# A change to a kernel

A Trainium2 kernel in raw Bass. Each change is traced through the code before it is run; then its result is given, and at the end why.

## The inputs

From the reference program:

~~~python
kernel_name = 'mk_macaron_d2_jaxref_r8_a08d59'
~~~

The reference program's inputs, by name, type and shape:

~~~text
L0_attn_x: float32 [8, 256, 256]
L0_attn_W_in: float32 [1024, 256]
L0_attn_conv_w: float32 [512, 4]
L0_attn_conv_b: float32 [512]
L0_attn_Wx: float32 [160, 512]
L0_attn_dt_ln_w: float32 [128]
L0_attn_b_ln_w: float32 [16]
L0_attn_c_ln_w: float32 [16]
L0_attn_Wdt: float32 [512, 128]
L0_attn_dt_bias: float32 [512]
L0_attn_A: float32 [512, 16]
L0_attn_D: float32 [512]
L0_attn_Wout: float32 [256, 512]
L0_ffn_gate_w: float32 [16, 256]
L0_ffn_w13: float32 [16, 352, 256]
L0_ffn_w2: float32 [16, 256, 176]
L0_ffn_sw13: float32 [704, 256]
L0_ffn_sw2: float32 [256, 352]
L1_attn_Wq: float32 [256, 256]
L1_attn_bq: float32 [256]
L1_attn_Wk: float32 [256, 256]
L1_attn_bk: float32 [256]
L1_attn_Wv: float32 [256, 256]
L1_attn_bv: float32 [256]
L1_attn_Wo: float32 [256, 256]
L1_attn_bo: float32 [256]
L1_ffn_SU_ug: float32 [256]
L1_ffn_SU_dp: float32 [1024]
L1_ffn_Wscale_ug: float32 [2048]
L1_ffn_Wscale_dp: float32 [256]
L1_ffn_W_up: float32 [1024, 256]
L1_ffn_W_gate: float32 [1024, 256]
L1_ffn_W_down: float32 [256, 1024]
~~~

## The kernel

This version passes the check below. Parts that the changes do not touch are left out, as marked.

~~~python
from contextlib import ExitStack
import numpy as np
import concourse.bass as bass
from concourse import mybir
F32 = mybir.dt.float32
F32R = mybir.dt.float32r
ALU = mybir.AluOpType
ACT = mybir.ActivationFunctionType
AX_X = mybir.AxisListType.X
P = 128
BATCH, SEQ, HID = 8, 256, 256
TOK = BATCH * SEQ
TILES = TOK // P
CHUNK = 512
NCH = TOK // CHUNK
KB = HID // P
EPS = 1e-5
NEXP, TOPK, EINT = 16, 6, 176
# ... lines 19 to 24 left out
IN, NST, KCONV, RANK = 512, 16, 4, 128
# ... lines 26 to 29 left out
class Sem:
    def __init__(self, k, name, per=0, credit=0, passes=0, total=0):
        self.per, self.key = per, k.kind + name
        key = self.key
        if key in k.used:
            self.sem, self.base = k.used[key]
        else:
            self.sem, self.base = k.ctx.enter_context(k.nc.semaphore(key)), credit
            if credit:
                k.credits.append(self)
        k.used[key] = self.sem, self.base + (total or passes * per)
    def at(self, count, it=0):
        v = it * self.per + (count + self.base)
        assert not isinstance(v, int) or v > 0, (self.key, count, it)
        return v
class Kern:
# ... lines 46 to 56 left out
        self.ident = self.keep("ident", [P, P])
# ... lines 58 to 62 left out
        self.half = self.keep("minus_half", [P, 16])
# ... lines 64 to 79 left out
    def at(self, name, shape, dt, off):
        return self.nc.alloc_sbuf_tensor_at(name, list(shape), dt, offset=off)
    def keep(self, name, shape, dt=F32):
        t = self.at(name, shape, dt, self.base)
        self.base += -(-4 * int(np.prod(shape[1:])) // 32) * 32
        return t
class Arena:
    def __init__(self, k, tag):
        self.k, self.tag, self.off = k, tag, k.arena
    def new(self, name, shape, dt=F32, over=None):
        off = self.off if over is None else over
        t = self.k.at(self.tag + name, shape, dt, off)
        end = off + -(-4 * int(np.prod(shape[1:])) // 32) * 32
        if over is None:
            self.off = end
        return t
def expert_rows(tile):
    at = tile * P
# ... lines 98 to 114 left out
class Tail:
# ... lines 116 to 171 left out
    def bank(self, p=1):
# ... lines 173 to 219 left out
    def act(self, e, c, slot):
        k, p = self.k, slot // 2
        if slot in (0, 2) and c < self.by_act:
            e.wait_ge(self.s_rs.sem, self.s_rs.at(p + 1, c))
            for j in range(2):
                m = e.activation(k.xst[:, p, j, :], k.X[:, c * 4 + 2 * p + j, :], ACT.Identity,
                                 bias=k.nm[:, p, j:j + 1], scale=k.rs[:, p, j:j + 1])
            m.then_inc(self.s_xs.sem, 1)
        if slot in (1, 3) and not self.last:
            e.wait_ge(self.s_fw.sem, self.s_fw.at(p + 1, c))
            e.activation(k.xH[:, :, bass.ds(c * CHUNK + p * 256, 256)],
                         self.bank(p).rearrange("p (k t) -> p k t", k=KB), ACT.Copy).then_inc(self.s_xH.sem, 1)
        if slot == 4:
            self.keep_logits(e, c, self.bank())
        if slot == 5:
            self.exps(e, c)
        if slot == 6:
            self.gates_hi(e, c, self.bank())
# ... lines 238 to 261 left out
    def keep_logits(self, e, c, bank):
        e.wait_ge(self.r_lgT.sem, self.r_lgT.at(1, c))
        e.activation(self.k.lgT[:], bank[0:2 * NEXP, :], ACT.Copy).then_inc(self.r_lgTs.sem, 1)
# ... lines 265 to 268 left out
    def gates_hi(self, e, c, bank):
        e.wait_ge(self.r_cT.sem, self.r_cT.at(1, c))
        e.activation(self.k.gate[:, bass.ds(c * CHUNK, CHUNK)], bank[0:NEXP, :], ACT.Copy).then_inc(self.r_cH.sem, 1)
    def choose(self, e, c, bank, part=None):
# ... lines 273 to 282 left out
        if part in (None, 0):
            over = red.unsqueeze(2).broadcast_to([P, t, NEXP])
# ... lines 285 to 287 left out
            step(e.tensor_tensor(lg, logits, over, ALU.subtract), wait=(part is None))
        if part == 0:
            return
        if part in (None, 1):
# ... lines 292 to 298 left out
            for j in range(t):
                if j == 0:
                    k.own(e)
                step(e.match_replace(rest[:, j, :], mx[:, j, :], ex[:, j, :], 0.0), wait=(part is None and j == t - 1))
# ... lines 303 to 329 left out
    def pool(self, e, c, slot):
        if slot in (0, 2) and not self.last:
            k, p = self.k, slot // 2
            e.wait_ge(self.s_ag.sem, self.s_ag.at(2 * p + 2, c))
            k.own(e)
            e.tensor_scalar(k.rs[:, p, :], k.mv[:, p, :, 1], EPS, None, ALU.add).then_inc(self.s_ve.sem, 1)
            e.wait_ge(self.s_ve.sem, self.s_ve.at(p + 1, c))
            if c < self.by_act:
                e.tensor_tensor(k.rs[:, p, :], k.rs[:, p, :], k.half[:, 0:2], ALU.pow).then_inc(self.s_pw.sem, 1)
                e.wait_ge(self.s_pw.sem, self.s_pw.at(2 * p + 1, c))
                e.tensor_tensor(k.nm[:, p, :], k.mv[:, p, :, 0], k.rs[:, p, :], ALU.mult).then_inc(self.s_pw.sem, 1)
                e.wait_ge(self.s_pw.sem, self.s_pw.at(2 * p + 2, c))
                e.tensor_scalar(k.nm[:, p, :], k.nm[:, p, :], -1.0, None, ALU.mult).then_inc(self.s_rs.sem, 1)
            else:
                e.tensor_tensor(k.rs[:, p, :], k.rs[:, p, :], k.half[:, 0:2], ALU.pow).then_inc(self.s_rs.sem, 1)
# ... lines 345 to 352 left out
    def stats(self, e, c, p):
        if self.last:
            return
        k = self.k
        if not self.entry:
            e.wait_ge(self.s_add.sem, self.s_add.at(p + 1, c))
        for j in range(2):
            if j == 0:
                k.own(e)
            e.bn_stats(k.st6[:, p, j, :], k.X[:, c * 4 + 2 * p + j, :]).then_inc(self.s_st.sem, 1)
        for j in range(2):
            e.wait_ge(self.s_st.sem, self.s_st.at(2 * p + j + 1, c))
            k.own(e)
            e.bn_aggr(k.mv[:, p, j, :], k.st6[:, p, j, :]).then_inc(self.s_ag.sem, 1)
# ... lines 367 to 375 left out
    def low(self, e, c, p):
        if self.last:
            return
        k = self.k
        e.wait_ge(self.s_xH.sem, self.s_xH.at(p + 1, c))
        cols = bass.ds(c * CHUNK + p * 256, 256)
        e.tensor_tensor(k.xL[:, :, cols], self.bank(p).rearrange("p (k t) -> p k t", k=KB),
                        k.xH[:, :, cols].bitcast(F32), ALU.subtract).then_inc(self.s_xL.sem, 1)
# ... lines 384 to 398 left out
class Glu:
# ... lines 400 to 412 left out
    def __init__(self, k, tag, sizes, pack, gates, before, tail, handed=False):
        self.prev = self.next = self.opening = self.beside = None
        self.handed, self.hands, self.guest, self.lends, self.led = handed, False, False, False, False
        tail.spare = True
# ... lines 417 to 419 left out
        self.before, self.tail = before, tail
        k.kind = "glu_"
        self.steps = [(g, c, t) for g, n in enumerate(sizes) for c in range(NCH) for t in range(n)]
        self.index = {at: j for j, at in enumerate(self.steps)}
# ... lines 424 to 506 left out
        at, cols = i % self.PIECES, slice(c * CHUNK, (c + 1) * CHUNK)
# ... lines 508 to 536 left out
    def pool(self, e):
        for c in range(1 if self.guest else NCH - 1 if self.handed else NCH, NCH):
            for slot in (0, 2):
                self.before.pool(e, c, slot)
        for c in range(NCH - 1 if self.hands or self.lends else NCH):
            for slot in (0, 2):
                self.tail.pool(e, c, slot)
    def gu(self, e, j):
# ... lines 545 to 553 left out
        for half in range(2):
# ... lines 555 to 558 left out
            m.then_inc((self.s_gu if half else self.s_gs).sem, 1)
# ... lines 560 to 613 left out
    def split_hi(self, e, n):
# ... lines 615 to 620 left out
        e.activation(self.wH[t][:], self.raw[:, r, :], ACT.Copy).then_inc(self.s_wH.sem, 1)
# ... lines 622 to 632 left out
    def scalar(self, e):
# ... lines 634 to 636 left out
        for j in range(self.N):
# ... lines 638 to 648 left out
            e.activation(self.hH[:, b, :], self.hb[:, b, :], ACT.Copy).then_inc(self.s_hH.sem, 1)
# ... lines 650 to 656 left out
            elif self.hands and j == self.N - 2:
# ... lines 658 to 660 left out
        elif not (self.hands or self.lends):
            self.tail.final(self.tail.act, e, self.next and self.next.lead_act)
    def take(self, e, n):
# ... lines 664 to 669 left out
        for p in range(2):
            if by_half and p == 0:
                e.wait_ge(self.s_half.sem, self.s_half.at(1))
            elif by_half:
# ... lines 674 to 680 left out
    def vector(self, e):
# ... lines 682 to 685 left out
        for j in range(self.N):
            b, (g, c, t) = j % 2, self.place(j)
            if j in self.gated:
                i = self.gated.index(j)
# ... lines 690 to 711 left out
            if tt == 4:
                tail.low(e, tc, 0)
# ... lines 714 to 722 left out
            if tt in (1, 2):
                tail.stats(e, tc, tt - 1)
            if tt == 4:
                tail.low(e, tc, 1)
            if self.beside:
                self.beside.beside_dve(e, j)
            elif self.hands and j == self.N - 2:
# ... lines 730 to 733 left out
        elif not (self.hands or self.lends):
            self.tail.final(self.tail.dve, e, self.next and self.next.lead_dve)
class Entry:
# ... lines 737 to 743 left out
        self.k, self.x, self.tail, self.prep, self.moe = k, x, tail, prep, moe
# ... lines 745 to 753 left out
    def pe(self, e, j):
        t, ps = self.tail, self.k.psum
# ... lines 756 to 760 left out
        if j in self.LOGITS:
# ... lines 762 to 765 left out
            elif c:
# ... lines 767 to 778 left out
    def act(self, e, j):
        t, ps = self.tail, self.k.psum
        if j + 2 < self.PAIRS:
            t.home = ps[:, 7, :]
            t.act(e, (j + 2) // 2, 2 * (j % 2) + 1)
        t.home = None
        if j in self.GATES:
            t.gates_hi(e, self.GATES[j], self.bank(self.GATES[j]))
        if j in self.LOGITS:
            t.keep_logits(e, self.LOGITS[j], self.bank(self.LOGITS[j]))
        if j - 1 in self.TURN:
            t.exps(e, self.TURN[j - 1])
# ... lines 791 to 793 left out
    def vector(self, e):
        t = self.tail
        for q in range(2):
            t.add(e, 0, q)
            t.stats(e, 0, q)
# ... lines 799 to 801 left out
        t.stats(e, 1, 0)
        t.low(e, 0, 0)
        self.moe.split_lo(e, 0)
        t.low(e, 0, 1)
        t.add(e, 1, 1)
        t.stats(e, 1, 1)
        t.norm(e, 1, 0)
        self.moe.split_lo(e, 1)
    def dve(self, e, j):
        t = self.tail
        if j + 2 < self.PAIRS:
            t.home = self.k.psum[:, 7, :]
            t.low(e, (j + 2) // 2, j % 2)
            t.home = None
    def dve_late(self, e, j):
# ... lines 817 to 819 left out
        if j + 4 < self.PAIRS:
            t.add(e, (j + 4) // 2, j % 2)
            t.stats(e, (j + 4) // 2, j % 2)
        for part in range(3):
            if j - part in self.TURN:
                c = self.TURN[j - part]
                t.choose(e, c, self.bank(c), part)
# ... lines 827 to 830 left out
    def pool(self, e):
        for q in range(self.PAIRS):
            self.tail.pool(e, q // 2, 2 * (q % 2))
class Reentry(Entry):
    BLOCKS = SCALES = {}
    def __init__(self, tail, moe):
        self.k, self.tail, self.moe = tail.k, tail, moe
    def pe(self, e, j):
# ... lines 839 to 841 left out
        elif j + 2 < self.PAIRS:
# ... lines 843 to 846 left out
    def act(self, e, j):
        if j == 0:
            for p in range(2):
                self.tail.act(e, 1, 2 * p)
        super().act(e, j)
class Scan:
# ... lines 853 to 859 stand in the diff
    ENDS = (7, 4)
    NORM = (RANK, 2 * NST)
    JOBS = {0: ("dt2", 0), 1: ("dt3", 0), 2: ("out0", -1, 0), 3: ("out0", -1, 1), 4: ("v0", 1, 0), 5: ("v0", 1, 1), 6: ("v1", 1, 0),
            7: ("v1", 1, 1), 8: ("h2", 1), 9: ("h3", 1), 10: ("out1", -1, 0), 11: ("out1", -1, 1), 12: ("v2", 1, 0), 13: ("v2", 1, 1),
            14: ("v3", 1, 0), 15: ("v3", 1, 1), 16: ("xp0", 1, 0), 17: ("xp0", 1, 1), 18: ("ms0", 1),
            20: ("dt0", 1), 21: ("dt1", 1), 22: ("xp1", 1, 0), 23: ("xp1", 1, 1), 24: ("ms1", 1),
            25: ("g2", 0), 26: ("g3", 0), 27: ("g0", 1), 29: ("h0", 2), 30: ("h1", 2), 31: ("g1", 1)}
    START = {2: ("h0", 1), 3: ("h1", 1), 10: ("g0", 0), 11: ("g1", 0)}
# ... lines 868 to 873 stand in the diff
        self.s_hin, self.s_hp = Sem(k, "hin"), Sem(k, "hp")
        self.s_cv, self.s_u = Sem(k, "cv"), Sem(k, "u")
        self.s_gin, self.s_sg = Sem(k, "gin"), Sem(k, "sg")
        self.s_xp, self.s_sq, self.s_xw = Sem(k, "xp"), Sem(k, "sq"), Sem(k, "xw")
        self.s_ms, self.s_ln, self.s_rt, self.s_nm = Sem(k, "ms"), Sem(k, "ln"), Sem(k, "rt"), Sem(k, "nm")
# ... lines 879 to 882 left out
        self.s_t, self.s_lost = Sem(k, "t"), Sem(k, "lost")
        self.s_delta, self.s_dtu, self.s_Du = Sem(k, "delta"), Sem(k, "dtu"), Sem(k, "Du")
# ... lines 885 to 891 stand in the diff
            it = self.job(q)
            if it and it[2] != 1:
                self.prior[it[0:2]], last = last, it[0:2]
        self.prior["out0", NCH - 1], self.prior["out1", NCH - 1] = last, None
        a = Arena(k, tag)
        new = a.new
        W = KB * 2 * IN
        self.sq = [new(f"squares{i}", [n, CHUNK]) for i, n in enumerate(self.NORM)]
        self.wt = [new(f"weighted{i}", [n, CHUNK]) for i, n in enumerate(self.NORM)]
# ... lines 901 to 906 left out
        self.st = [new(f"state{i}", [P, 2, CHUNK]) for i in range(self.NBUF)]
        self.bc = new("BC", [P, 2, CHUNK], F32R)
        assert a.off <= k.arena + Glu.MOE_END
        a.off = k.arena + Glu.MOE_END
        at = a.off
        self.raw = new("w_raw", [P, W])
# ... lines 913 to 918 stand in the diff
        self.cw, self.cb = new("conv_w", [P, IB, KCONV]), new("conv_b", [P, IB])
        self.lnw = [new("dt_ln", [P, 1]), new("bc_ln", [2 * NST, 1])]
        self.mean = [new("mean_ts", [P, P]), new("mean_bc", [2 * NST, 2 * NST])]
# ... lines 922 to 927 stand in the diff
        self.yg = acc.new("gated", [P, IB, CHUNK])
        self.ax, self.t = acc.new("exp", [P, 2, CHUNK]), acc.new("lost", [P, 2, CHUNK])
# ... lines 930 to 936 left out
    def unit(q):
        c, r = divmod(q, 2 * NST)
        return c, r // NST, r % NST
    def job(self, q):
        c, r = divmod(q, self.UNITS)
        name, ahead, *half = self.JOBS.get(r, (None, 0))
        if c == NCH - 1 and r in self.LAST:
            name, ahead, *half = self.LAST[r]
        if c == 0 and r in self.START:
            name, ahead, *half = self.START[r]
        part = half[0] if half else None
        return (name, c + ahead, part) if name and 0 <= c + ahead < NCH else None
    def freed(self, e):
        e.wait_ge(self.s_o.sem, self.s_o.at(4 * NCH))
    def spent(self, e):
# ... lines 952 to 958 stand in the diff
        e.wait_ge(self.s_Du.sem, self.s_Du.at(4 * NCH - 2))
# ... lines 960 to 967 left out
    def sync(self, e):
        for q in range(self.N):
            c, h, n = self.unit(q)
            if q == self.N - self.UNITS + 12 and self.next:
                self.emptied(e)
                self.next.first(e)
            if q % self.UNITS == 0:
                e.wait_ge(self.s_nm.sem, self.s_nm.at(2 * c + 2))
                e.dma_start(self.table[c], self.wt[1][0:NST, :]).then_inc(self.s_kept.sem, 16)
# ... lines 977 to 984 left out
    def early(self, e):
# ... lines 986 to 1002 left out
        for m in range(IB):
            e.wait_ge(self.prev.s_hL.sem, self.prev.s_hL.at(step + 1))
            step += 1
            for tap in range(KCONV):
                e.tensor_scalar(self.taps[:, m, tap, :], self.k.ident[:], self.cw[:, m, tap:tap + 1], None,
                                ALU.mult).then_inc(self.s_diag.sem, 1)
        for m in range(IB):
            e.tensor_scalar(self.Dd[:, m, :], self.k.ident[:], self.D[:, m:m + 1], None,
                            ALU.mult).then_inc(self.s_diag.sem, 1)
    def pool(self, e):
        def inputs(q):
            c, h, n = self.unit(q)
            if n == 0:
                e.wait_ge(self.s_dtu.sem, self.s_dtu.at(2 * c + h + 1))
# ... lines 1017 to 1024 stand in the diff
        for slot in (0, 2):
# ... lines 1026 to 1028 left out
        for q in range(self.N):
            c, r = divmod(q, self.UNITS)
# ... lines 1031 to 1036 left out
            if r in (6, 8, 9, 11):
                (self.lose, self.lost, self.step, self.times_u)[(6, 8, 9, 11).index(r)](e, c, 1)
            if r in (24, 25, 26, 28) and c + 1 < NCH:
                (self.lose, self.lost, self.step, self.times_u)[(24, 25, 26, 28).index(r)](e, c + 1, 0)
            if r == 29 and c + 1 < NCH:
                e.wait_ge(self.s_m.sem, self.s_m.at(q + 4))
                self.rows_lo(e, c + 1)
# ... lines 1044 to 1051 stand in the diff
    def normed(self, e, c, i):
        e.wait_ge(self.s_rt.sem, self.s_rt.at(2 * c + i + 1))
        e.wait_ge(self.s_xw.sem, self.s_xw.at(2 * c + i + 1))
        e.tensor_tensor(self.wt[i][:], self.wt[i][:], self.sq[i][:], ALU.mult).then_inc(self.s_nm.sem, 1)
# ... lines 1056 to 1069 left out
    def times_u(self, e, c, h):
# ... lines 1071 to 1073 left out
        if c:
            e.wait_ge(self.s_m.sem, self.s_m.at(self.UNITS * (c - 1) + NST * (h + 1)))
        e.tensor_tensor(self.dtu[:, m, :], self.delta[:, m, :], self.pair(c, h), ALU.mult).then_inc(self.s_dtu.sem, 1)
    def rows_lo(self, e, c):
        e.wait_ge(self.s_bH.sem, self.s_bH.at(c + 1))
        e.tensor_tensor(self.bc[32:32 + 2 * NST, c % 2, :], self.wt[1][:], self.bc[0:2 * NST, c % 2, :].bitcast(F32),
# ... lines 1080 to 1092 left out
    def vacant(self, e, prior):
        if prior is None:
            return
        name, c = prior
        i = int(name[-1]) if name[-1].isdigit() else 0
        if name == "b0":
            e.wait_ge(self.s_m.sem, self.s_m.at(1))
        elif name[0] == "h":
            e.wait_ge(self.s_hp.sem, self.s_hp.at(4 * c + i + 1))
        elif name[0] == "v":
            e.wait_ge(self.s_u.sem, self.s_u.at(4 * c + i + 1))
        elif name[0] == "g":
            e.wait_ge(self.s_sg.sem, self.s_sg.at(4 * c + i + 1))
        elif name[0:2] == "xp":
            e.wait_ge(self.s_xw.sem, self.s_xw.at(2 * c + i + 1))
        elif name[0:2] == "ms":
            e.wait_ge(self.s_ln.sem, self.s_ln.at(2 * c + i + 1))
        elif name[0:2] == "dt":
            e.wait_ge(self.s_relu.sem, self.s_relu.at(4 * c + i + 1))
        elif name[0:3] == "out":
# ... lines 1113 to 1118 stand in the diff
            cols = slice(c * CHUNK, (c + 1) * CHUNK)
            self.before.ready(e, c)
# ... lines 1121 to 1125 left out
        def conv(c, m, bank, part):
            e.wait_ge(self.s_hp.sem, self.s_hp.at(4 * c + m + 1))
            for tap in range(2 * part, 2 * part + 2):
                x = e.matmul(ps[:, bank, :].rearrange("p (s t) -> p s t", s=2), self.taps[:, m, tap, :],
                             self.hp[:, m % 2, :, tap:tap + SEQ], start=(tap == 0), stop=(tap == KCONV - 1))
            if part:
                x.then_inc(self.s_cv.sem, 1)
        def x_proj(c, i, bank, part):
            a, n = ((0, RANK), (RANK, 2 * NST))[i]
            for ib in range(2 * part, 2 * part + 2):
# ... lines 1136 to 1138 left out
            if part:
# ... lines 1140 to 1144 left out
        def times(c, m, bank):
            e.wait_ge(self.s_nm.sem, self.s_nm.at(2 * c + 1))
            e.matmul(ps[:, bank, :], self.Wdt[:, m * P:(m + 1) * P], self.wt[0][:], start=True,
                     stop=True).then_inc(self.s_dt.sem, 1)
        def output(c, p, bank, part):
            e.wait_ge(self.s_yg.sem, self.s_yg.at(2 * c + 2))
            for j in range(2) if part is None else (part,):
# ... lines 1152 to 1155 left out
                x.then_inc(self.s_o.sem, 1)
        def job(it, bank):
# ... lines 1158 to 1163 stand in the diff
            elif name[0] == "g":
                project(c, IB + i, bank).then_inc(self.s_gin.sem, 1)
            elif name[0] == "v":
                conv(c, i, bank, part)
            elif name[0:2] == "xp":
                x_proj(c, i, bank, part)
            elif name[0:2] == "ms":
                mean(c, i, bank)
            elif name[0:2] == "dt":
                times(c, i, bank)
            elif name[0:3] == "out":
                output(c, i, bank, part)
# ... lines 1176 to 1179 left out
        def begin():
# ... lines 1181 to 1186 left out
            for ib in range(IB):
                e.wait_ge(self.s_u.sem, self.s_u.at(ib + 1))
                for i, (a, n) in enumerate(((0, RANK), (RANK, 2 * NST))):
# ... lines 1190 to 1202 left out
            e.matmul(ps[:, self.BANK, :], self.pick[:, 0:1].broadcast_to([P, P]), self.bc[:, 0, :], start=True,
                     stop=True).then_inc(self.s_b0.sem, 1)
# ... lines 1205 to 1230 stand in the diff
                e.matmul(ps[:, 4 + m % 2, :], self.Dd[:, m, :], self.u(c, m), start=False,
                         stop=False).then_inc(self.s_Du.sem, 1)
        if self.next:
            self.next.lead_pe(e)
        for i, bank in enumerate(self.ENDS):
# ... lines 1236 to 1238 left out
    def scalar(self, e):
        k, ps = self.k, self.k.psum
# ... lines 1241 to 1243 left out
        def first_tap(i):
            e.wait_ge(self.s_hp.sem, self.s_hp.at(i + 1))
            e.activation(self.u(0, i).rearrange("p (s t) -> p s t", s=2), self.hp[:, i % 2, :, 0:SEQ], ACT.Copy,
                         scale=self.cw[:, i, 0:1]).then_inc(self.s_tap0.sem, 1)
        def weighted(c, i, bank):
            e.activation(self.wt[i][:], ps[0:self.NORM[i], bank, :], ACT.Copy,
                         scale=self.lnw[i][:]).then_inc(self.s_xw.sem, 1)
# ... lines 1251 to 1256 stand in the diff
            if name[0] == "h":
                e.wait_ge(self.s_hin.sem, self.s_hin.at(n + 1))
                if n >= 2:
                    e.wait_ge(self.s_cv.sem, self.s_cv.at(n - 1))
                e.activation(self.hp[:, i % 2, :, KCONV - 1:], ps[:, bank, :].rearrange("p (s t) -> p s t", s=2),
                             ACT.Copy).then_inc(self.s_hp.sem, 1)
            elif name[0] == "v":
# ... lines 1264 to 1272 left out
            elif name[0] == "g":
# ... lines 1274 to 1278 left out
            elif name[0:2] == "xp":
                n = 2 * c + i
                if c:
                    e.wait_ge(self.s_nm.sem, self.s_nm.at(n - 1))
# ... lines 1283 to 1289 left out
            elif name[0:2] == "ms":
# ... lines 1291 to 1294 left out
                e.activation(self.sq[i][:], self.sq[i][:], ACT.Exp, scale=-0.5).then_inc(self.s_rt.sem, 1)
            elif name[0:2] == "dt":
# ... lines 1297 to 1301 left out
                if i % 2:
                    e.wait_ge(self.s_abs.sem, self.s_abs.at(n + 1))
                    e.activation(self.ax[:], self.ax[:], ACT.Exp, scale=-1.0).then_inc(self.s_e.sem, 1)
            elif name[0:2] == "ln":
# ... lines 1306 to 1308 left out
        def log(c, h):
# ... lines 1310 to 1313 left out
            e.activation(self.t[:], self.ax[:], ACT.Copy, bias=1.0).then_inc(self.s_w.sem, 1)
# ... lines 1315 to 1318 left out
            if b:
                e.wait_ge(self.s_l.sem, self.s_l.at(b + 1))
                e.activation(self.t[:], self.t[:], ACT.Copy, bias=-1.0).then_inc(self.s_w1.sem, 1)
        def decays(q):
            c, h, n = self.unit(q)
            if q >= 2:
                e.wait_ge(self.s_scan.sem, self.s_scan.at(q - 1))
# ... lines 1326 to 1329 left out
            for m in range(2):
                i = 2 * h + m
                x = e.activation(ps[:, 2 * (q % 2) + m, :].rearrange("p (s t) -> p s t", s=2)[:, :, 1:],
# ... lines 1333 to 1338 stand in the diff
                e.wait_ge(self.s_C.sem, self.s_C.at(self.UNITS * (c - 1)))
            e.activation(self.bc[0:2 * NST, c % 2, :], self.wt[1][:], ACT.Copy).then_inc(self.s_bH.sem, 1)
        e.wait_ge(self.s_one.sem, self.s_one.at(3))
        self.prev.freed(e)
        for it, bank in ((("h0", 0), 0), (("h1", 0), 1), (("v0", 0), None), (("h2", 0), 2), (("v1", 0), None),
                         (("h3", 0), 3), (("v2", 0), None), (("v3", 0), None)):
# ... lines 1345 to 1358 left out
        for q in range(self.N):
            c, r = divmod(q, self.UNITS)
            if q + 2 < self.N:
                decays(q + 2)
            if q and self.job(q - 1):
                take(self.job(q - 1), self.BANK)
            if r == 5:
# ... lines 1366 to 1373 stand in the diff
                self.next.lead_act(e)
        if not self.next:
            self.tail.final(self.tail.act, e)
    def vector(self, e):
        k, ps = self.k, self.k.psum
        def convolve(i):
            e.wait_ge(self.s_hp.sem, self.s_hp.at(i + 1))
            u = self.u(0, i).rearrange("p (s t) -> p s t", s=2)
            e.wait_ge(self.s_tap0.sem, self.s_tap0.at(i + 1))
# ... lines 1383 to 1388 left out
        def scan(q):
            st, b = self.st[q % self.NBUF][:].rearrange("p m t -> p (m t)"), 2 * (q % 2)
            e.wait_ge(self.s_dA.sem, self.s_dA.at(q + 1))
            e.wait_ge(self.s_m.sem, self.s_m.at(q + 1))
            e.tensor_tensor_scan(st, ps[:, b:b + 2, :].rearrange("p b t -> p (b t)"), st, 0.0, ALU.mult,
                                 ALU.add).then_inc(self.s_scan.sem, 1)
# ... lines 1395 to 1405 stand in the diff
            e.tensor_tensor(self.yg[:, m, :], ps[:, 4:6, :], self.sg[:, m, :], ALU.mult).then_inc(self.s_yg.sem, 1)
        def add(c, p, bank=self.BANK):
# ... lines 1408 to 1410 left out
        def low(c, p):
            self.tail.home = ps[:, self.BANK, :]
            self.tail.low(e, c, p)
            self.tail.home = None
        tail = self.before
# ... lines 1416 to 1422 left out
        for p in range(2):
            tail.stats(e, NCH - 1, p)
# ... lines 1425 to 1430 left out
        e.wait_ge(self.s_nm.sem, self.s_nm.at(2))
        e.tensor_copy(self.bc[0:2 * NST, 0, :], self.wt[1][:]).then_inc(self.s_bH.sem, 1)
# ... lines 1433 to 1437 left out
        e.tensor_tensor(self.st[0][:], self.dtu[:, 0:2, :], ps[:, self.BANK, :].unsqueeze(1).broadcast_to([P, 2, CHUNK]),
                        ALU.mult).then_inc(self.s_m.sem, 1)
# ... lines 1440 to 1454 stand in the diff
        for p in range(2):
            add(NCH - 1, p, self.ENDS[p])
        if not self.next:
            self.tail.final(self.tail.dve, e)
class Attention:
    UNITS = 8
    N = NCH * UNITS
    ROWS = 3 * HD + 2
    PAIRS = HEADS // 2
    JOBS = {(0, 1): ("v1", 0), (1, 1): ("q0", 1), (2, 0): ("ln0", -1), (2, 1): ("k0", 1), (3, 1): ("out1", -1),
            (4, 1): ("q1", 1), (5, 1): ("k1", 1), (6, 0): ("ln1", -1), (6, 1): ("v0", 1), (7, 1): ("out0", 0)}
    BANK, NORM = 7, 5
    def __init__(self, k, tag, ins, before, tail, rows, fixed):
        self.k, self.ins, self.before, self.tail = k, ins, before, tail
# ... lines 1469 to 1484 left out
        for c in range(NCH):
            for u in range(self.UNITS):
# ... lines 1487 to 1490 left out
        self.prior["out1", NCH - 1] = last
        a = Arena(k, tag)
        new = a.new
# ... lines 1494 to 1496 left out
        assert a.off <= k.arena + Glu.FFN_LOW
        a.off = k.arena + Glu.FFN_LOW
        self.st = [new(f"stack{i}", [P, KB, 4, CHUNK], F32R) for i in range(2)]
        W = KB * HID
        self.wH, self.wL = new("w_hi", [P, 4 * W], F32R), new("w_lo", [P, 4 * W], F32R)
        assert a.off <= Glu.early_at(k)
        a.off = Glu.ffn_raw_at(k)
        self.raw, self.mraw = new("w_raw", [P, 4 * W]), new("mask_raw", [P, P])
        assert a.off <= k.nc.sbuf_usable_end
        own = Arena(k, tag)
        own.off = k.gate_at
        new = own.new
# ... lines 1509 to 1513 left out
        self.sum, self.rec = new("p_sum", [P, 3, 8]), new("recip", [P, 3, 8])
        assert own.off <= k.gate_at + 4 * TOK
        acc = Arena(k, tag)
        acc.off = k.acc_at
        self.fix = [acc.new(n, [64, CHUNK], t) for n, t in (("fix", F32), ("fix_hi", F32R), ("fix_lo", F32R))]
        acc.off = k.acc_at
# ... lines 1520 to 1522 left out
    def job(self, c, u, slot):
        name, ahead = self.JOBS.get((u, slot), (None, 0))
        if not name or name == "v1" and c == 0 or name == "out1" and c == 0 or c + ahead >= NCH:
            return None
        return name, c + ahead
    @staticmethod
    def unit(n):
        c, u = divmod(n, 8)
        return c, u // 4, u // 2 % 2, u % 2
    def head(self, y, g):
        half, x = y // 2, 2 * g + y % 2
        return slice(64 * half, 64 * half + self.ROWS), x
    def weight(self, which, kb):
        at = (which * KB + kb) * HID
# ... lines 1537 to 1543 left out
    def guest(self, part, e, c, slot):
        tail, c = self.norm_of(c)
        tail.home = self.k.psum[:, self.NORM, :]
        {"pe": tail.pe, "both": tail.both}[part](e, c, slot)
        tail.home = None
# ... lines 1549 to 1555 left out
    def sync(self, e):
# ... lines 1557 to 1564 left out
        for kb in range(KB):
            for half in range(2):
                r = 64 * half + 3 * HD
                e.dma_start(self.st[0][r:r + 2, kb, :, :].bitcast(F32),
                            self.fixed[0][32:34, :].unsqueeze(1).broadcast_to([2, 4, CHUNK])
                            ).then_inc(self.s_fill.sem, 16)
                for i in range(2):
                    rows = self.fixed[i][8 * kb:8 * kb + 8, :].rearrange("(m two) t -> two m t", two=2)
                    e.dma_start(self.st[1][r + i:r + i + 1, kb, :, :].bitcast(F32),
                                rows[half:half + 1, :, :]).then_inc(self.s_fill.sem, 16)
        for c in range(NCH):
            for kb in range(KB):
                n = KB * c + kb
                for i in range(2):
                    e.wait_ge(self.s_lo.sem, self.s_lo.at(2 * n + i + 1))
                    for part, tile in enumerate((self.stH, self.stL)):
                        e.dma_start(self.rows[part, i, c, kb * P:(kb + 1) * P, :],
                                    tile[:, i, :].bitcast(F32)).then_inc(self.s_row[i].sem, 16)
                for i in range(2):
# ... lines 1584 to 1586 left out
                    for part, r in zip(((0, 1, 0), (0, 0, 1))[i], (0, HD, 2 * HD)):
                        src = self.rows[part, i, c, kb * P:(kb + 1) * P, :].rearrange("(m h d) t -> h d m t", h=2, d=HD)
                        for half in range(2):
                            at = 64 * half + r
                            e.dma_start(self.st[i][at:at + HD, kb, :, :].bitcast(F32), src[half]).then_inc(self.s_stack[i][kb].sem, 16)
        if self.tail.last:
            self.tail.sync(e)
    def pool(self, e):
        def bias(c):
            e.wait_ge(self.before.s_xs.sem, self.before.s_xs.at(2, c))
            x = self.k.X[:, 4 * c:4 * c + 4, :]
            e.tensor_tensor(x, x, self.bo[:].unsqueeze(1).broadcast_to([P, 4, HID]), ALU.add).then_inc(self.s_bo.sem, 1)
        def divide(n):
            e.wait_ge(self.s_rec.sem, self.s_rec.at(n + 1))
            r = n % 3
            for at, p, w in ((0, self.p0[:, r, :, :], P), (4, self.p1[:, r, :, :], SEQ)):
                m = e.tensor_tensor(p, p, self.rec[:, r, at:at + 4].unsqueeze(2).broadcast_to([P, 4, w]), ALU.mult)
            m.then_inc(self.s_p.sem, 1)
        e.wait_ge(self.s_load.sem, self.s_load.at(16 * self.LOADS))
        for c in range(NCH - 1):
            bias(c)
        self.prev.freed(e)
        e.memset(self.v[:], 0.0).then_inc(self.s_one.sem, 1)
        divide(0)
        for n in range(self.N):
            c, u = divmod(n, self.UNITS)
            if n + 1 < self.N:
                divide(n + 1)
            if u in (0, 4):
                tail, tc = self.norm_of(c - 1)
                tail.pool(e, tc, u // 2)
            if c == 0 and u == 6:
                bias(NCH - 1)
    def vacant(self, e, job):
        name, c = self.prior[job]
        n = int(name[-1])
        if name in ("q0", "k0", "q1", "k1"):
            e.wait_ge(self.s_lo.sem, self.s_lo.at(self.block(name, c) + 1))
        elif name in ("v0", "v1"):
            e.wait_ge(self.s_v.sem, self.s_v.at(2 * c + n + 1))
        else:
            e.wait_ge(self.tail.s_add.sem, self.tail.s_add.at(n + 1, c))
    @staticmethod
    def block(name, c):
        return 4 * c + ("q0", "k0", "q1", "k1").index(name)
    def project(self, e, name, c, bank):
        k, which, kb = self.k, "qk".index(name[0]), int(name[1])
# ... lines 1634 to 1647 left out
    def tensor(self, e):
        k, ps = self.k, self.k.psum
# ... lines 1650 to 1719 left out
        def turn(n, groups, norm):
            e.wait_ge(self.s_p.sem, self.s_p.at(n + 1))
            if norm and 2 in groups:
                tail, tc = self.norm_of(norm[1])
                e.wait_ge(tail.s_xL.sem, tail.s_xL.at(int(norm[0][-1]) + 1, tc))
            for t in groups:
                if n and t < 2:
                    e.wait_ge(self.s_pt01.sem, self.s_pt01.at(2 * n - 1 + t))
                elif n:
                    e.wait_ge(self.s_pt2.sem, self.s_pt2.at(n))
                for x in range(4):
                    if t == 2:
                        block = self.p1[:, n % 3, x, P:]
                    elif x % 2:
                        block = self.p1[:, n % 3, 2 * t + x // 2, 0:P]
                    else:
                        block = self.p0[:, n % 3, 2 * t + x // 2, :]
                    m = e.transpose(ps[:, 3 + t, x * P:(x + 1) * P], block, k.ident[:])
                m.then_inc(self.s_T.sem, 1)
# ... lines 1739 to 1785 left out
    def beside_act(self, e, j):
# ... lines 1787 to 1790 left out
        if j == 13:
            e.activation(self.wH[:, W:], self.raw[:, W:], ACT.Copy).then_inc(self.s_wh.sem, 1)
# ... lines 1793 to 1831 left out
    def scalar(self, e):
        k, ps = self.k, self.k.psum
        def values_out(c, p, bank):
# ... lines 1835 to 1840 left out
            e.activation(v, ps[:, bank, :].rearrange("p (a z d) -> p a z d", z=2, d=HD), ACT.Copy).then_inc(self.s_v.sem, 1)
# ... lines 1842 to 1874 left out
        def keep(n, t):
            e.wait_ge(self.s_T.sem, self.s_T.at(3 * n + t + 1))
            if n > 1:
                e.wait_ge(self.s_pv.sem, self.s_pv.at(n - 1))
            e.activation(self.pt[:, n % 2, t, :], ps[:, 3 + t, :], ACT.Copy).then_inc(self.s_pt01.sem, 1)
# ... lines 1880 to 1905 left out
    def vector(self, e):
        k, ps = self.k, self.k.psum
# ... lines 1908 to 1913 left out
        def add(c, p):
# ... lines 1915 to 1917 left out
            e.tensor_tensor(x, x, ps[:, self.BANK, :], ALU.add).then_inc(self.tail.s_add.sem, 1)
# ... lines 1919 to 1938 left out
        def recip(n):
# ... lines 1940 to 1942 left out
            e.reciprocal(self.rec[:, n % 3, :], self.sum[:, n % 3, :]).then_inc(self.s_rec.sem, 1)
        def keep(n):
            e.wait_ge(self.s_T.sem, self.s_T.at(3 * n + 3))
            if n > 1:
                e.wait_ge(self.s_pv.sem, self.s_pv.at(n - 1))
            e.tensor_copy(self.pt[:, n % 2, 2, :], ps[:, 5, :]).then_inc(self.s_pt2.sem, 1)
# ... lines 1949 to 1980 left out
class Prep:
# ... lines 1982 to 1996 left out
        arena.off = moe.end
        new = arena.new
# ... lines 1999 to 2003 left out
        self.sum = new("sum", [P, KB, 512])
# ... lines 2005 to 2039 left out
    def scalar(self, e, n):
        e.wait_ge(self.s_mm.sem, self.s_mm.at(n + 1))
        if n < self.NB:
            if n >= 2:
                e.wait_ge(self.s_bf.sem, self.s_bf.at(2 * n - 2))
            e.activation(self.t1[:, n % 2, :], self.k.psum[:, 7, :], ACT.Copy).then_inc(self.s_ev.sem, 1)
# ... lines 2046 to 2071 left out
    def pool(self, e):
        step = self.PACE
        e.wait_ge(self.s_ev.sem, self.s_ev.at(self.NB + 2))
        for stage, h in enumerate((1, 2, 4)):
            a, b = (x[:].rearrange("p (n two h) f -> p n two (h f)", two=2, h=h)
                    for x in (self.d[stage % 2], self.d[(stage + 1) % 2]))
            n, f = max(4 // h // 2, 1), 256 * h if h < 4 else 512
            if stage:
                e.wait_ge(self.s_d.sem, self.s_d.at(4 * stage))
            for to, op in enumerate((ALU.add, ALU.subtract)):
                e.wait_ge(self.moe.s_hL.sem, self.moe.s_hL.at(step + 1))
                step += 1
                for x in range(2):
                    rows, cols = (slice(x * n, (x + 1) * n), slice(0, f)) if h < 4 else (slice(0, 1), slice(x * f, (x + 1) * f))
                    e.tensor_tensor(b[:, rows, to, cols], a[:, rows, 0, cols], a[:, rows, 1, cols],
                                    op).then_inc(self.s_d.sem, 1)
        e.wait_ge(self.s_d.sem, self.s_d.at(12))
        for t in range(FFN_TILES):
            if t % 4 == 0:
                e.wait_ge(self.moe.s_hL.sem, self.moe.s_hL.at(step + 1))
                step += 1
            e.tensor_scalar(self.d[1][:, t, :], self.d[1][:, t, :], self.sd[:, t:t + 1], None,
                            ALU.mult).then_inc(self.s_d.sem, 1)
        e.wait_ge(self.s_d.sem, self.s_d.at(12 + FFN_TILES))
        for t in range(0, FFN_TILES, 2):
            if t % 4 == 0:
                e.wait_ge(self.moe.s_hL.sem, self.moe.s_hL.at(step + 1))
                step += 1
            e.tensor_tensor(self.d[1][:, t:t + 2, :], self.d[1][:, t:t + 2, :],
                            self.cd[:].unsqueeze(1).broadcast_to([P, 2, HID]), ALU.mult).then_inc(self.s_d.sem, 1)
def program(nc, ins, out, stages=6):
    with ExitStack() as ctx:
# ... lines 2104 to 2140 left out
        def _(e):
            for s in k.credits:
                e.sem_inc(s.sem, s.base)
            e.dma_start(k.ident[:], ins["ident"]).then_inc(k.s_const.sem, 16)
# ... lines 2145 to 2161 left out
        def _(e):
            e.memset(k.half[:], -0.5).then_inc(k.s_half.sem, 1)
# ... lines 2164 to 2190 left out
def layout(inputs):
# ... lines 2192 to 2199 left out
    for half in range(2):
# ... lines 2201 to 2222 left out
    out["state_pick"][:4 * NST] = np.tile(np.eye(2 * NST, dtype=f32), (2, 1))
# ... lines 2224 to 2258 left out
~~~

## The check

Each version is built for the chip and then run in the instruction-level simulator with its race detector on. The run must end, and the outputs must be finite and agree with the reference within bounds. A version can fail by a data race, a semaphore race, a deadlock, NaN or inf, wrong values, a read of memory that it has not written, or a refusal by the build. The simulator fills memory that was never written with NaN and refuses most reads of bytes that still belong to an earlier tile.

## Change 1, to the kernel above

~~~diff
--- before.py
+++ after.py
@@ -853,7 +853,8 @@
     UNITS = 2 * NST
     N = NCH * UNITS
     NBUF = 4
-    LAST = {13: ("ln0", 1 - NCH), 19: ("ln1", 1 - NCH)}
+    LAST = {4: ("out1", -1, 0), 5: ("out1", -1, 1), 6: ("g2", 0), 7: ("g3", 0), 8: ("ln0", 1 - NCH), 10: ("ln1", 1 - NCH),
+            11: ("ct", 0), 25: (None, 0), 26: (None, 0)}
     RING = 4
     BOTH = "natural_log_exp_and_others"
     BANK = 7
@@ -868,6 +869,7 @@
     DIAG = {0: (0,), 1: (1,), 19: (2, 3)}
     def __init__(self, k, tag, ins, before, tail, table):
         self.k, self.ins, self.before, self.tail, self.table = k, ins, before, tail, table
+        self.TURNED = [(NCH - 1) * self.UNITS + r for r in (12, 14, 18, 20, 22, 24, 26, 28, 30)]
         k.kind = tag
         self.s_load, self.s_wh, self.s_wl = Sem(k, "load"), Sem(k, "wh"), Sem(k, "wl")
         self.s_one, self.s_zero, self.s_diag = Sem(k, "one"), Sem(k, "zero"), Sem(k, "diag")
@@ -885,7 +887,8 @@
         self.s_dA, self.s_m, self.s_scan = Sem(k, "dA"), Sem(k, "m"), Sem(k, "scan")
         self.s_C, self.s_z, self.s_y, self.s_yg = Sem(k, "C"), Sem(k, "z"), Sem(k, "y"), Sem(k, "yg")
         self.s_o, self.s_tap, self.s_b0 = Sem(k, "o"), Sem(k, "tap"), Sem(k, "b0")
-        self.s_tap0 = Sem(k, "tap0")
+        self.s_tap0, self.s_ct = Sem(k, "tap0"), Sem(k, "ct")
+        self.s_turn, self.s_zT, self.s_zsum = Sem(k, "turn"), Sem(k, "zT"), Sem(k, "zsum")
         tail.by_act, tail.s_pw = 2, Sem(k, "pw", 4, passes=NCH)
         self.prior, last = {}, ("b0", 0)
         for q in range(self.N):
@@ -913,6 +916,7 @@
         self.wL = new("w_lo", [P, W], F32R, over=at)
         self.wH = new("w_hi", [P, W], F32R)
         self.Wx, self.Wdt, self.Wout = new("Wx", [P, IB, XP]), new("Wdt", [P, IN]), new("Wout", [P, IB, HID])
+        self.zT = new("turned_weighted", [P, 2, 4, 2 * P], over=a.off)
         self.taps, self.Dd = new("taps", [P, IB, KCONV, P]), new("D_diag", [P, IB, P])
         self.hp = new("conv_in", [P, 2, 2, SEQ + KCONV - 1])
         self.Bs = new("B_rows", [P, self.RING, CHUNK])
@@ -922,6 +926,7 @@
         self.eps = new("eps", [P, 1])
         self.dtb, self.A, self.D = new("dt_bias", [P, IB]), new("A", [P, IB, NST]), new("D", [P, IB])
         self.eye, self.pick = new("state_pick_raw", [P, 2 * NST]), new("state_pick", [P, 2 * NST], F32R)
+        self.CT = new("C_turned", [P, 4, 2 * NST])
         assert a.off <= k.nc.sbuf_usable_end, a.off
         acc = Arena(k, tag)
         acc.off = k.acc_at
@@ -952,7 +957,10 @@
         e.wait_ge(self.s_Du.sem, self.s_Du.at(4 * NCH))
         e.wait_ge(self.s_dtu.sem, self.s_dtu.at(2 * NCH))
         e.wait_ge(self.s_yg.sem, self.s_yg.at(2 * NCH - 1))
+    def weighed(self, q):
+        return q + 1 - sum(x <= q for x in self.TURNED)
     def emptied(self, e):
+        e.wait_ge(self.s_ct.sem, self.s_ct.at(1))
         e.wait_ge(self.s_dt.sem, self.s_dt.at(IB * NCH))
         e.wait_ge(self.s_kept.sem, self.s_kept.at(16 * NCH))
         e.wait_ge(self.s_bc.sem, self.s_bc.at(NCH))
@@ -1017,8 +1025,10 @@
             if q == 1:
                 e.wait_ge(self.s_m.sem, self.s_m.at(1))
             e.wait_ge(self.s_B[q % self.RING].sem, self.s_B[q % self.RING].at(16 * ((q - 1) // self.RING + 1)))
-            if q >= self.NBUF:
-                e.wait_ge(self.s_y.sem, self.s_y.at(q - self.NBUF + 1))
+            if q - self.NBUF in self.TURNED:
+                e.wait_ge(self.s_turn.sem, self.s_turn.at(2 * self.TURNED.index(q - self.NBUF) + 3))
+            elif q >= self.NBUF:
+                e.wait_ge(self.s_y.sem, self.s_y.at(self.weighed(q - self.NBUF)))
             e.tensor_tensor(self.st[q % self.NBUF][:], self.dtu[:, 2 * h:2 * h + 2, :],
                             self.Bs[:, q % self.RING, :].unsqueeze(1).broadcast_to([P, 2, CHUNK]),
                             ALU.mult).then_inc(self.s_m.sem, 1)
@@ -1044,8 +1054,8 @@
                 e.wait_ge(self.s_bc.sem, self.s_bc.at(c + 2))
             if self.next and q in (self.N - 5, self.N - 4):
                 self.next.split_lo(e, q + 5 - self.N)
-            if c == NCH - 1 and r in (7, 14):
-                self.tail.pool(e, 0, 2 * (r == 14))
+            if c == NCH - 1 and r in (3, 5):
+                self.tail.pool(e, 0, 2 * (r == 5))
         if not self.next:
             for slot in (0, 2):
                 self.tail.pool(e, NCH - 1, slot)
@@ -1113,6 +1123,8 @@
             e.wait_ge(self.tail.s_add.sem, self.tail.s_add.at(i + 1, c))
         elif name[0:2] == "ln":
             e.wait_ge(self.tail.s_xL.sem, self.tail.s_xL.at(i + 1, c))
+        elif name == "ct":
+            e.wait_ge(self.s_ct.sem, self.s_ct.at(1))
     def tensor(self, e):
         k, ps = self.k, self.k.psum
         def project(c, m, bank):
@@ -1158,6 +1170,12 @@
             name, c, part = it
             if part != 1:
                 self.vacant(e, self.prior[name, c])
+            if name == "ct":
+                for tb in range(4):
+                    x = e.transpose(ps[:, bank, tb * 2 * NST:(tb + 1) * 2 * NST], self.wt[1][:, tb * P:(tb + 1) * P],
+                                    k.ident[0:2 * NST, 0:2 * NST])
+                x.then_inc(self.s_turn.sem, 1)
+                return
             i = int(name[-1])
             if name[0] == "h":
                 project(c, i, bank).then_inc(self.s_hin.sem, 1)
@@ -1205,26 +1223,60 @@
             e.wait_ge(self.s_relu.sem, self.s_relu.at(2))
         def spread(q):
             c, h, n = self.unit(q)
+            if q in self.TURNED:
+                return
             if q and q % self.UNITS == 0:
                 e.wait_ge(self.s_bc.sem, self.s_bc.at(c + 1))
             x = NST + n
             e.matmul(ps[:, 6, :], self.pick[:, x:x + 1].broadcast_to([P, P]), self.bc[:, c % 2, :], start=True,
                      stop=True).then_inc(self.s_C.sem, 1)
+        def turn(q, part):
+            i = self.TURNED.index(q)
+            if part == 0:
+                e.wait_ge(self.s_scan.sem, self.s_scan.at(q + 1))
+            if i or part:
+                e.wait_ge(self.s_zT.sem, self.s_zT.at(2 * i + part))
+            else:
+                e.wait_ge(self.s_ct.sem, self.s_ct.at(1))
+            for tb in range(2):
+                for m in range(2):
+                    at = (2 * part + tb) * P
+                    x = e.transpose(ps[:, self.BANK, tb * 2 * P + m * P:tb * 2 * P + (m + 1) * P],
+                                    self.st[q % self.NBUF][:, m, at:at + P], k.ident[:])
+            x.then_inc(self.s_turn.sem, 1)
+        def turned_sums(q):
+            i = self.TURNED.index(q)
+            e.wait_ge(self.s_zT.sem, self.s_zT.at(2 * i + 2))
+            for m in range(2):
+                for tb in range(4):
+                    x = e.matmul(ps[:, 4 + m, tb * P:(tb + 1) * P], self.zT[:, i % 2, tb, m * P:(m + 1) * P], k.ident[:],
+                                 start=False, stop=False)
+            x.then_inc(self.s_zsum.sem, 1)
         begin()
         spread(0)
         for q in range(self.N):
             c, h, n = self.unit(q)
+            if q in self.TURNED:
+                turn(q, 0)
+                spread(q + 1)
+                continue
             if n == 0 and q:
-                e.wait_ge(self.s_z.sem, self.s_z.at(q + 1))
+                e.wait_ge(self.s_z.sem, self.s_z.at(self.weighed(q)))
                 spread(q + 1)
                 e.wait_ge(self.s_yg.sem, self.s_yg.at(2 * c + h))
+            if q - 1 in self.TURNED:
+                turn(q - 1, 1)
+                if n == NST - 1:
+                    turned_sums(q - 1)
             if n or not q:
-                e.wait_ge(self.s_z.sem, self.s_z.at(q + 1))
+                e.wait_ge(self.s_z.sem, self.s_z.at(self.weighed(q)))
                 if q + 1 < self.N:
                     spread(q + 1)
             for m in range(2):
                 x = e.matmul(ps[:, 4 + m, :], k.ident[:], self.st[q % self.NBUF][:, m, :], start=(n == 0), stop=(n == NST - 1))
             x.then_inc(self.s_y.sem, 1)
+            if q - 1 in self.TURNED and n < NST - 1:
+                turned_sums(q - 1)
             if self.job(q):
                 job(self.job(q), self.BANK)
             for m in self.DIAG.get(q % self.UNITS, ()):
@@ -1251,6 +1303,11 @@
         def take(it, bank):
             name, c = it[0:2]
             if it[2:] == (0,):
+                return
+            if name == "ct":
+                e.wait_ge(self.s_turn.sem, self.s_turn.at(1))
+                e.activation(self.CT[:].rearrange("p b n -> p (b n)"), ps[:, bank, 0:8 * NST],
+                             ACT.Copy).then_inc(self.s_ct.sem, 1)
                 return
             i = int(name[-1])
             n = 4 * c + i
@@ -1333,6 +1390,15 @@
                                  self.delta[:, i, :].rearrange("p (s t) -> p s t", s=2)[:, :, 1:],
                                  ACT.Exp, scale=self.A[:, i, n:n + 1])
             x.then_inc(self.s_dA.sem, 1)
+        def keep(q, part):
+            i, n = self.TURNED.index(q), self.unit(q)[2]
+            e.wait_ge(self.s_turn.sem, self.s_turn.at(2 * i + part + 2))
+            if part == 0 and i >= 2:
+                e.wait_ge(self.s_zsum.sem, self.s_zsum.at(i - 1))
+            for tb in range(2):
+                x = e.activation(self.zT[:, i % 2, 2 * part + tb, :], ps[:, self.BANK, tb * 2 * P:(tb + 1) * 2 * P], ACT.Copy,
+                                 scale=self.CT[:, 2 * part + tb, NST + n:NST + n + 1])
+            x.then_inc(self.s_zT.sem, 1)
         def rows_hi(c):
             e.wait_ge(self.s_nm.sem, self.s_nm.at(2 * c + 2))
             if c >= 2:
@@ -1366,8 +1432,11 @@
                 log(c, 1)
             if r == 23 and c + 1 < NCH:
                 log(c + 1, 0)
-            if c == NCH - 1 and r in (9, 16):
-                self.tail.act(e, 0, 2 * (r == 16))
+            for part in range(2):
+                if q - part in self.TURNED:
+                    keep(q - part, part)
+            if c == NCH - 1 and r in (6, 8):
+                self.tail.act(e, 0, 2 * (r == 8))
             if r == 27 and c + 1 < NCH:
                 rows_hi(c + 1)
             if q == self.N - 8 and self.next:
@@ -1395,11 +1464,11 @@
         def weigh(q):
             st = self.st[q % self.NBUF]
             e.wait_ge(self.s_scan.sem, self.s_scan.at(q + 1))
-            e.wait_ge(self.s_C.sem, self.s_C.at(q + 1))
+            e.wait_ge(self.s_C.sem, self.s_C.at(self.weighed(q)))
             e.tensor_tensor(st[:], st[:], ps[:, 6, :].unsqueeze(1).broadcast_to([P, 2, CHUNK]), ALU.mult).then_inc(self.s_z.sem, 1)
         def gate(c, h):
             b, m = 2 * c + h, slice(2 * h, 2 * h + 2)
-            e.wait_ge(self.s_y.sem, self.s_y.at(NST * (b + 1)))
+            e.wait_ge(self.s_y.sem, self.s_y.at(self.weighed(NST * (b + 1) - 1)))
             e.wait_ge(self.s_sg.sem, self.s_sg.at(4 * c + 2 * h + 2))
             if c:
                 e.wait_ge(self.s_o.sem, self.s_o.at(4 * c))
@@ -1440,15 +1509,17 @@
         for q in range(self.N):
             c, r = divmod(q, self.UNITS)
             scan(q)
-            if c and r in (5, 13):
+            if c and r in (5, 7 if c == NCH - 1 else 13):
                 add(c - 1, 0 if r == 5 else 1)
-            if c == NCH - 1 and r in (15, 21):
-                low(0, r // 21)
+            if c == NCH - 1 and r in (10, 12):
+                low(0, r // 12)
+            if q in self.TURNED:
+                continue
             weigh(q)
             if q and r % NST == 0:
                 gate((q - 1) // self.UNITS, 0 if r else 1)
-            if c == NCH - 1 and r in (5, 13):
-                self.tail.stats(e, 0, int(r == 13))
+            if c == NCH - 1 and r in (1, 3):
+                self.tail.stats(e, 0, int(r == 3))
         gate(NCH - 1, 1)
         for p in range(2):
             self.tail.stats(e, 1, p)
~~~

### Trace

1. Hunks in diff order.
- `LAST` moves last-chunk jobs: out1 to r 4,5; g2,g3 to 6,7; ln0 to 8; ln1 to 10. It adds ct at 11 and blanks 25,26.
- `TURNED` lists q = 108,110,114,...,126. New semaphores are ct, turn, zT and zsum.
- `zT` is laid over `taps`. `CT` is new.
- `weighed` is new. `emptied` gains a wait on `s_ct`.
- Pool changes its `st` reuse waits and moves tail.pool to r 3,5.
- `vacant` learns ct. The PE gets the ct transposes, `turn` and `turned_sums` (banks 7, 4, 5).
- ScalarE gets the ct take and `keep`, and tail.act moves to r 6,8.
- VectorE gets new `s_C` and `s_y` counts, moves add, low and stats, and skips weigh on turned units.

2. Jobs skipped by the PE `continue`. Turned r are 12,14,18,20,22,24,26,28,30. In chunk 3 the entries v2, v3, ms0, dt0, xp1, ms1 and h1 reach past the last chunk and give None, and 26 is blanked. `DIAG` names 0, 1 and 19, none of them turned. Nothing is lost.

3. Space and overlay. `zT` is 2*4*256*4 = 8192 bytes and `taps` is 4*4*128*4 = 8192 bytes, the same range. The last conv is v3 for chunk 3 at r 15 of chunk 2. The first `zT` write follows `s_turn`, incremented by a later PE instruction, and the Trainium skill's tensor engine page says MATMULs complete in program order. `CT` adds 512 bytes; the total cannot be formed from the printed lines.

4. Counts. ct makes `s_turn` 1, and turn (i, part) makes it 2i+part+2, which is what `keep` waits for. Pool waits for 2i+3, the second part. For q=107, `weighed` is 108; for q=109 it is 109, since one unit is turned; for q=127 it is 119. `s_z`, `s_y` and non-turned `s_C` each rise once per non-turned unit, so these agree.

5. Banks. Turn part 0 of i=0 waits `s_ct` 1, part 1 waits `s_zT` 2i+1, and the next part 0 waits 2i. Bank 7 is therefore read out before each rewrite. `zT` slot i%2 is rewritten after `s_zsum` i-1, the sums of i-2. At the end, `turned_sums(126)` waits `s_zT` 18 before the PE reaches out0 in bank 7. Bank 6: at a turned q, spread(q+1) follows the `s_z` wait made at q-1. All ordered.

6. Values. lhsT is [time, channel] and rhs is identity, giving [channel, time] in columns tb*128, added with start=False after the n=0 start. The scale column is NST+n of `CT`, a C row, with time on partitions. `CT` is written and read on ScalarE; the read waits `s_turn` 2, and the PE gave that only after `s_ct` 1. The arithmetic holds.

7. Moved jobs in chunk 3. out1 at r 4 waits `s_add` from vector r 5, which needs only scan(5). g2 at 6 waits add at vector r 7, which needs scan(7). g3 at 7 and ln0 at 8 wait `s_sg` from ScalarE r 7 and 8. ln1 at 10 waits low(0,0) at vector r 10. Each needs scans at most one unit ahead, whose inputs have a free buffer. These close, provided B rows keep arriving.

8. Who supplies B rows, and can that queue stall? `inputs(q)` waits `s_B[q % RING]` at 16*((q-1)//4+1); for q=108 that is 16*27 on slot 0. The rows come back from `table[c]`, which `sync` writes when `q % self.UNITS == 0`. The load lines themselves are left out. The loop computes `c, h, n = self.unit(q)`, and the table for chunk c is written inside iteration 32c, so a load for unit 32c cannot precede that iteration. That indicates the load for q is issued in iteration q, after the opening lines.

9. The opening lines are `if q == self.N - self.UNITS + 12 and self.next:` then `self.emptied(e)`. N = 128, so this is q = 108. Before the change, `emptied` waited, in its printed lines, on dt, kept, bc and Du 14, all reached early in chunk 3 or before. It now waits `s_ct` 1 first. Does `s_ct` 1 need anything that the sync queue still owes?

10. Trace back from `s_ct`. It is incremented in `take(("ct",3,None))`, run by ScalarE in iteration 108 as `job(q - 1)`. Ahead of it in that iteration stands `decays(110)`, which waits `s_scan.at(109)`, the completion of scan(108).

11. scan(108) on VectorE waits `s_m.at(109)`, Pool's input product for unit 108. `inputs(108)` waits the B row DMA of unit 108, and by step 8 the sync queue issues that only after `emptied` returns. The cycle is: sync at emptied, `s_ct`, ScalarE decays(110), scan(108), `s_m` 109, `s_B` for 108, sync.

12. A second path closes the same ring. The PE job ct in iteration 107 calls `vacant` on prior ("ln1", 0), which waits `s_xL` 2. That comes from `low(0, 1)` at vector r 12, placed after `scan(q)` for q=108. Even without decays, ct would need scan(108).

13. Could it be avoided? It needs `self.next` to be set. The code `self.next.first(e)` and `emptied` exist for that case, and the wait was added for it. Loads running ahead of the iteration would also avoid it, yet step 8's table write at the chunk boundary speaks against that. Slot reuse does not help either: nothing printed prefetches unit 108.

14. Weighing. New PSUM, `st`, `zT` and `CT` accesses are ordered and values agree. The one fault is the in-order sync queue waiting on `s_ct` at q=108 while holding back the B row that ct itself depends on. It is certain on every schedule and should stop the run in the last chunk, so a deadlock is forecast. The remaining doubt is the left-out load lines.

Verdict before the run: it deadlocks (chance of passing: 14 in 100).

### Result

The version deadlocked.

~~~text
DeadlockException: Deadlock detected!
simulate(): machine quiescent with 24 timeline(s) still parked — deadlock:
  core 0 I-14587: parked on SemWait { wait: SyncWait { sync_type: semaphore, id: 111, ant_name: Some("tail_xL"), wait_mode: sem_ge_imm, wait_value: Some(19), wait_reg: None }, receive_overhead_ns: 29 }
  core 0 I-2093: parked on SemWait { wait: SyncWait { sync_type: semaphore, id: 179, ant_name: Some("scan_B0"), wait_mode: sem_ge_imm, wait_value: Some(432), wait_reg: None }, receive_overhead_ns: 8 }
  core 0 I-4706: parked on SemWait { wait: SyncWait { sync_type: semaphore, id: 196, ant_name: Some("scan_m"), wait_mode: sem_ge_imm, wait_value: Some(109), wait_reg: None }, receive_overhead_ns: 7 }
  core 0 I-844: parked on SemWait { wait: SyncWait { sync_type: semaphore, id: 206, ant_name: Some("scan_ct"), wait_mode: sem_ge_imm, wait_value: Some(1), wait_reg: None }, receive_overhead_ns: 0 }
  core 0 I-8830: parked on SemWait { wait: SyncWait { sync_type: semaphore, id: 197, ant_name: Some("scan_scan"), wait_mode: sem_ge_imm, wait_value: Some(109), wait_reg: None }, receive_overhead_ns: 8 }
[cut]
~~~

## Trying a fix

Steps 9 to 12 found this ring: `scan_ct` 1 is the sync wait in `emptied`, `scan_B0` 432 unit 108's input, `scan_m` 109 its scan, `scan_scan` 109 `decays(110)`, and `tail_xL` the job ct. A repair must issue row 108 before that wait; the cut hides other timelines.

~~~diff
--- before.py
+++ after.py
@@ -977,5 +977,5 @@
         for q in range(self.N):
             c, h, n = self.unit(q)
-            if q == self.N - self.UNITS + 12 and self.next:
+            if q == self.N - self.UNITS + 16 and self.next:
                 self.emptied(e)
                 self.next.first(e)
~~~

At q=112 the rows through unit 111 have been issued, while ct needs scans only through 108, so `s_ct` 1 can arrive before row 112 is held back. The guard before `next.first` stays whole. Counts and space are unchanged. The remaining risk is a later load in left-out lines, an early reader of the next stage's weights there, or an overlap of `zT` or `CT` with those loads that the deadlock hid. Chance of passing: 77 in 100.

The patched version passed the check.

The pass confirms that starting the next stage's loads at q = 112 ends the deadlock. It does not cover a chip, where the patched version was not run. The patch cures the fault; what it gives up is the four-unit earlier start of those loads. "A repair must issue row 108 before that wait" is too strong: running ct before `scan(108)` would also open the ring. "The rows through unit 111 have been issued" rests on left-out load lines.

## Why change 1 failed

The rule comes from the code: a wait on an in-order queue must not need work which that queue has still to issue. Before the change, `emptied` kept to it at q = 108: its printed counts, such as `s_Du` 14, reached at r 1 of the last chunk, need no row from unit 108 on. The waits form a true cycle, so a chip would hang too (not run).

The trace in hindsight. Steps 9 to 11 decided it and hold. Step 12, offered as a second path, is where the PE likely parked, on `tail_xL`. Steps 8 and 13 inferred, with the load lines left out, that unit 108's row is issued after `emptied`; the `scan_B0` entry supports that, and so does the pass with the call moved to q = 112. The counts and bank order of steps 4 to 6 agree with the code, and the patched version, which keeps all those lines, passed.

To carry over. When a wait is added to an in-order queue, follow the awaited event back through every engine's earlier work, including the bank-release wait of its job, and check that none of it needs a load or other work that the queue issues after the wait.
